# A change to a kernel

A Trainium2 kernel in raw Bass. Each change is traced through the code before it is run; then its result is given, and at the end why.

## The inputs

From the reference program:

~~~python
kernel_name = 'mk_adaln_ffn_d1_seqx_r4_ae4c08'
~~~

The reference program's inputs, by name, type and shape:

~~~text
x: float32 [2, 1024, 256]
itok_BxS_0_999: int32 [2, 1024]
itok_BxS_0_4: int32 [2, 1024]
cond_512: float32 [2, 128]
cond_64: float32 [2, 64]
fside_Bx32_0: float32 [2, 32]
mask_BxS_ik0: int32 [2, 1024]
L0_cond_pw_g: float32 [250, 256]
L0_cond_pw_b: float32 [250, 256]
L0_cond_cp_g: float32 [5, 256]
L0_cond_cp_b: float32 [5, 256]
L0_cond_tm_g: float32 [5, 256]
L0_cond_tm_b: float32 [5, 256]
L0_cond_ms_g: float32 [3, 256]
L0_cond_ms_b: float32 [3, 256]
L0_cond_mem_W1: float32 [128, 256]
L0_cond_mem_b1: float32 [256]
L0_cond_mem_W2: float32 [256, 256]
L0_cond_mem_b2: float32 [256]
L0_cond_mem_g: float32 [256]
L0_cond_mem_be: float32 [256]
L0_cond_noi_W1: float32 [64, 256]
L0_cond_noi_b1: float32 [256]
L0_cond_noi_W2: float32 [256, 256]
L0_cond_noi_b2: float32 [256]
L0_cond_noi_g: float32 [256]
L0_cond_noi_be: float32 [256]
L0_cond_res_W1: float32 [32, 256]
L0_cond_res_b1: float32 [256]
L0_cond_res_W2: float32 [256, 256]
L0_cond_res_b2: float32 [256]
L0_cond_res_g: float32 [256]
L0_cond_res_be: float32 [256]
L0_cond_int_W1: float32 [1536, 256]
L0_cond_int_b1: float32 [256]
L0_cond_int_W2: float32 [256, 256]
L0_cond_int_b2: float32 [256]
L0_cond_int_g: float32 [256]
L0_cond_int_be: float32 [256]
L0_cond_aw: float32 [6]
L0_ffn_Wg: float32 [8, 256]
L0_ffn_W1: float32 [8, 512, 256]
L0_ffn_b1: float32 [8, 512]
L0_ffn_A1: float32 [8, 16, 256]
L0_ffn_B1: float32 [8, 512, 16]
L0_ffn_W2: float32 [8, 256, 512]
L0_ffn_b2: float32 [8, 256]
L0_ffn_A2: float32 [8, 16, 512]
L0_ffn_B2: float32 [8, 256, 16]
L0_ffn_W3: float32 [8, 512, 256]
L0_ffn_b3: float32 [8, 512]
L0_ffn_A3: float32 [8, 16, 256]
L0_ffn_B3: float32 [8, 512, 16]
~~~

## The kernel

This version passes the check below. Parts that the changes do not touch are left out, as marked.

~~~python
from collections import namedtuple
from contextlib import ExitStack
import numpy as np
import concourse.bass as bass
from concourse import mybir
F32 = mybir.dt.float32
F16 = mybir.dt.float16
BF16 = mybir.dt.bfloat16
I32 = mybir.dt.int32
U32 = mybir.dt.uint32
ALU = mybir.AluOpType
ACT = mybir.ActivationFunctionType
AX_X = mybir.AxisListType.X
P = 128
T, D, H, E, R, K = 2048, 256, 512, 8, 16, 2
DC, HC = D // P, H // P
TILES = T // P
KB = 2
BT = KB * P
NB = T // BT
NBATCH = 2
SLOT_TILES = (T * K) // P + E - 1
PAD = P
WE = 2 * D * H // P + D * H // P
HALF = 512
HALVES = WE // HALF
LA13, LB, LA2 = slice(0, 2 * D), slice(2 * D, 2 * D + 2 * H + D), slice(2 * D + 2 * H + D, 3 * D + 3 * H)
LORA = LA2.stop
LK13 = 2 * D + 2 * H
BE = 2 * H + D
WSCALE = 64.0
EPS = 1e-5
NKIND = 3
ROWS = 96
# ... lines 35 to 37 left out
NET = NET_W2 + 3 * DC * D
ds = bass.ds
def build(nc, a, out):
    with ExitStack() as ctx:
        def sb(name, shape, dt):
            return ctx.enter_context(nc.sbuf_tensor(name, shape, dt))
        def psum(name, shape, dt=F32):
            return ctx.enter_context(nc.psum_tensor(name, shape, dt))
        S = namedtuple("Semaphores", SEMAPHORES)(*[ctx.enter_context(nc.semaphore(n)) for n in SEMAPHORES.split()])
        u_rows = nc.dram_tensor("u_rows", (T, 2 * D), F16, kind="Internal").ap()
        lora_d = nc.dram_tensor("lora_d", (E, 3, R, LORA), F16, kind="Internal").ap()
        w_hi = sb("w_hi", [P, E * WE], F16)
        w_lo = sb("w_lo", [P, E * WE], F16)
# ... lines 51 to 53 left out
        before = sb("before", [P, P], F16)
# ... lines 55 to 62 left out
        region = sb("region", [P, REGION], F32)
        at = [0]
        def part(words, dt=F32):
            v = region[:, at[0]:at[0] + words]
            at[0] += words
            return v if dt == F32 else v.bitcast(dt)
# ... lines 69 to 77 left out
        norm_rows = norm_flat.rearrange("p (k d) -> p k d", k=3)
# ... lines 79 to 88 left out
        c_sb = c_flat.rearrange("p (k d) -> p k d", k=KB)
# ... lines 90 to 99 left out
        c_st, c_mv = small[:, 32:44], small[:, 44:48].rearrange("p (k n) -> p k n", k=KB)
        x_ve, x_rs = small[:, 48:50], small[:, 50:52]
        h_ve, h_rs = small[:, 52:54], small[:, 54:56]
        c_ve, c_rs = small[:, 56:58], small[:, 58:60]
# ... lines 104 to 154 left out
        y_gated = [part(D) for _ in range(2)]
        gather_now = [part(1, I32) for _ in range(2)]
        scatter_now = [part(1, I32) for _ in range(2)]
        slot_rows = part(SLOT_TILES * 2, I32).rearrange("p (i n) -> p i n", n=2)
        slot_gate = part(SLOT_TILES)
        tile_expert = part(SLOT_TILES, I32)
        NC_ = K * TILES
# ... lines 162 to 196 left out
        def after(engine, semaphore, count):
            if not isinstance(count, int) or count > 0:
                engine.wait_ge(semaphore, count)
        def before_plain(engine, semaphore, count):
            engine.wait_ge(semaphore, count)
            if not isinstance(count, int):
                engine.sem_inc(S.passed, 1)
        def experts_of(engine, i):
            if isinstance(i, int):
                first, n = max(i - 2, 0), min(i + 2, SLOT_TILES) - max(i - 2, 0)
            else:
                first, n = i - 2, 4
            _, e = nc.values_load_multi_w_load_instructions(tile_expert[0:1, ds(first, n)], engines=(engine,),
                                                            min_val=0, max_val=E - 1,
                                                            skip_runtime_bounds_check_because="1 to E experts have "
                                                            "started at any tile, and it is their count less one")
            missing = 2 - i if isinstance(i, int) and i < 2 else 0
            return [None] * missing + list(e) + [None] * 4
        @block.sync
        def _(sp):
# ... lines 217 to 224 left out
            sp.dma_start(int_w1[:, 4:10, :], w1_v[:, 4:10, :]).then_inc(S.w1x_in, 16)
            sp.dma_start(xt_v[:, 2 * KB:3 * KB, :], x_v[:, 2 * KB:3 * KB, :]).then_inc(S.x_third, 16)
            sp.dma_start(net, a.net).then_inc(S.net_in, 16)
            sp.dma_start(net_rows[0:NBATCH, :], a.net_rows.partition_broadcast(NBATCH)).then_inc(S.net_rows_in, 16)
            xT_v = a.xT.rearrange("(c p) t -> p c t", p=P)
            sp.dma_start(xT[:, :, 0:2 * BT], xT_v[:, :, 0:2 * BT]).then_inc(S.xT_first, 16)
            def load_weights(e, parts):
                for p in parts:
                    w = (a.W1T, a.W3T, a.W2T)[p]
                    after(sp, S.w_sum, (e - 1) * HALVES + 2 * p + 2)
                    sp.dma_start(w_stage[p], w[ds(e * P, P), :]).then_inc((S.w1s_in, S.w3s_in, S.w2s_in)[p], 16)
            def load_lora(e, columns, used):
                sp.wait_ge(S.lora_ps, (e - 1) * HALVES + used)
                sp.dma_start(lora_k[0:3 * R, columns], lora_rows[ds(e * 3 * R, 3 * R), columns]
                             ).then_inc(S.lora_k13_in if used == 4 else S.lora_k2_in, 16)
            def store_rows(b):
                after(sp, S.u_lo, b + 1)
                sp.dma_start(u_rows[ds(b * BT, BT), :].rearrange("(k p) n -> p k n", p=P),
                             u_split).then_inc(S.u_out, 16)
            def load_expert(e, rows):
                load_weights(e, (0,))
                load_lora(e, slice(0, LK13), 4)
                load_weights(e, (1,))
                if rows:
                    store_rows(e - 2)
                load_lora(e, slice(LK13, LORA), 6)
                load_weights(e, (2,))
# ... lines 252 to 263 left out
            sp.dma_start(int_w2g, a.int_w2g.rearrange("(c p) n -> p c n", p=P)).then_inc(S.int_w2_in, 16)
            sp.dma_start(norm_flat, a.norm_rows.partition_broadcast(P)).then_inc(S.norm_in, 16)
            for src, parts in ((lora_h, high), (lora_l, low)):
                for q, columns in parts:
# ... lines 268 to 278 left out
            sp.wait_ge(S.lg, NB)
            sp.wait_ge(S.u_lo, NB)
            sp.wait_ge(S.w_lo, E * HALVES)
            sp.wait_ge(S.u_out, 16 * NB)
            sp.dma_start(biases, a.biases.partition_broadcast(P)).then_inc(S.biases_in, 16)
# ... lines 284 to 286 left out
        def _(pool):
# ... lines 288 to 301 left out
            def gather_path(b):
                if not isinstance(b, int) or b:
                    pool.wait_ge(S.h_pre, b)
                n = b + 1
                pool.tensor_copy(path_now, path_ids[:, ds(b * KB, KB)]).then_inc(S.path_now, 1)
                before_plain(pool, S.path_now, n)
                for k in range(KB):
                    pool.indirect_dma_start(pw_rows[:, k, :], None, a.path_tab,
                                            bass.IndirectOffsetOnAxis(ap=path_now[:, k:k + 1], axis=0)
                                            ).then_inc(S.path_in, 16)
            def rstd(mv, ve, rs, mv_ready, n, shifted, done, count):
                pool.wait_ge(mv_ready, n)
                pool.tensor_tensor(ve, mv, eps_sb[0:rs.shape[0], 0:rs.shape[1]], ALU.add).then_inc(shifted, 1)
                pool.wait_ge(shifted, count)
                pool.tensor_tensor(rs, ve, minus_half[0:rs.shape[0], 0:rs.shape[1]], ALU.pow).then_inc(done, 1)
            def rstd_x(b):
                rstd(x_mv[:, :, 1], x_ve, x_rs, S.x_mv, (b + 1) * KB, S.x_ve, S.x_rstd, b + 1)
            def rstd_h(b):
                rstd(h_mv[:, :, 1], h_ve, h_rs, S.h_mv, (b + 1) * KB, S.h_ve, S.h_rstd, b + 1)
            def rstd_c(b):
                rstd(c_mv[:, :, 1], c_ve, c_rs, S.c_mv, (b + 1) * KB, S.c_ve, S.c_rstd, b + 1)
            def low_part(e, h):
                n = e * HALVES + h
                pool.wait_ge(S.w_hi, n + 1)
                pool.tensor_tensor(w_lo[:, ds(e * WE + h * HALF, HALF)], w_full[h % 3],
                                   w_hi[:, ds(e * WE + h * HALF, HALF)], ALU.subtract).then_inc(S.w_lo, 1)
            def scale_u(b):
                pool.wait_ge(S.chat, (b + 1) * KB)
                after(pool, S.uT_ps, b)
                after(pool, S.u_lo, b)
                g = norm_rows[:, 1:2, :].to_broadcast([P, KB, D])
                be = norm_rows[:, 2:3, :].to_broadcast([P, KB, D])
                pool.tensor_tensor(u, c_sb, g, ALU.mult).then_inc(S.u_scaled, 1)
                pool.wait_ge(S.u_scaled, b + 1)
                pool.tensor_tensor(u, u, be, ALU.add).then_inc(S.u, 1)
            pool.wait_ge(S.ids_in, 16)
            gather_path(0)
            pool.iota(iota_p[:, :], [[1, P]], base=0, channel_multiplier=0,
                      allow_small_or_imprecise_dtypes=True).then_inc(S.const, 1)
            pool.iota(iota_e[:, :], [[1, E]], base=0, channel_multiplier=0,
                      allow_small_or_imprecise_dtypes=True).then_inc(S.const, 1)
            pool.iota(iota_s[:, :], [[1, SLOT_TILES]], base=0, channel_multiplier=0,
                      allow_small_or_imprecise_dtypes=True).then_inc(S.const, 1)
            pool.iota(token1[:, :, :], [[0, K], [P, TILES]], base=1, channel_multiplier=1,
                      allow_small_or_imprecise_dtypes=True).then_inc(S.const, 1)
            pool.iota(pad_row[:, :], [[0, 1]], base=T + 1, channel_multiplier=1,
                      allow_small_or_imprecise_dtypes=True).then_inc(S.const, 1)
            pool.memset(ones16[:, :], 1.0).then_inc(S.const, 1)
            rstd_x(0)
            rstd_h(0)
            gather_path(1)
            rstd_x(1)
            pool.wait_ge(S.lora_hi, 2)
            for half in (slice(0, LORA // 2), slice(LORA // 2, LORA)):
                pool.tensor_tensor(lora_l[:, half], lora_f[:, half], lora_h[:, half], ALU.subtract).then_inc(S.lora_lo, 1)
            rstd_h(1)
            gather_path(2)
            def block_of(b, first=False, norms=True, paths=True):
                if not first:
                    rstd_c(b - 1)
                low_part(b, 0)
                if first:
                    rstd(mlp_mv[0:NBATCH, :, 1], v_ve[0:NBATCH, :], v_rs[0:NBATCH, :], S.v_mv, 3, S.v_ve, S.v_rstd, 1)
                else:
                    scale_u(b - 1)
                if norms:
                    rstd_x(b + 2)
                low_part(b, 1)
                low_part(b, 2)
                if norms:
                    rstd_h(b + 2)
                low_part(b, 3)
                if paths:
                    gather_path(b + 3)
                low_part(b, 4)
                low_part(b, 5)
            block_of(0, first=True)
            block_of(1)
            with pool.Fori(2, NB - 3) as b:
                block_of(b)
            block_of(NB - 3, paths=False)
            block_of(NB - 2, norms=False, paths=False)
            block_of(NB - 1, norms=False, paths=False)
            rstd_c(NB - 1)
            scale_u(NB - 1)
            def gather_rows(i, h, v):
                after(pool, (S.rowsT_ps0, S.rowsT_ps1)[v], h)
                n = i + 1
                pool.tensor_copy(gather_now[v], slot_rows[:, ds(i, 1), 0]).then_inc(S.gather_now, 1)
                before_plain(pool, S.gather_now, n)
                pool.indirect_dma_start(rows_in[v], None, u_rows,
                                        bass.IndirectOffsetOnAxis(ap=gather_now[v], axis=0)
                                        ).then_inc((S.rows0, S.rows1)[v], 16)
            def add_rows(i, h, v):
                after(pool, (S.added1, S.added0)[v], 16 * (h + v))
                n = i + 1
                pool.tensor_copy(scatter_now[v], slot_rows[:, ds(i, 1), 1]).then_inc(S.scatter_now, 1)
                pool.wait_ge(S.scatter_now, n)
                before_plain(pool, S.y_gated, n)
                pool.indirect_dma_start(out, bass.IndirectOffsetOnAxis(ap=scatter_now[v], axis=0),
                                        y_gated[v], None, compute_op=ALU.add
                                        ).then_inc((S.added0, S.added1)[v], 16)
            pool.wait_ge(S.u_out, 16 * NB)
            pool.wait_ge(S.slot_rows, 2)
            pool.wait_ge(S.out_in, 32)
            ahead = 5
# ... lines 408 to 422 left out
        def _(act):
            act.dma_start(aw_sb, a.aw.partition_broadcast(P)).then_inc(S.aw_in, 16)
            act.dma_start(gain_f, a.gains).then_inc(S.gain_in, 16)
            act.dma_start(shift_Z, a.shiftZ.rearrange("(c p) k r -> p c k r", p=P)).then_inc(S.shift_in, 16)
            act.dma_start(lora_f, a.lora).then_inc(S.lora_in, 16)
            act.wait_ge(S.aw_max, 1)
            act.activation(aw_e, aw_sb, ACT.Exp, bias=aw_m, accum_out=aw_s).then_inc(S.aw_exp, 1)
# ... lines 430 to 436 left out
            for k in range(3):
                for c in range(DC):
                    act.activation(mlp_h[:, k, c, :], ps_lora[:, (k * DC + c) * 2:(k * DC + c) * 2 + 2], ACT.Silu,
                                   bias=mlp_b1[:, k, c:c + 1]).then_inc(S.mlp_h, 1)
            def high_part(e, h):
                n = e * HALVES + h
                act.wait_ge(S.w_sum, n + 1)
                act.copy(w_hi[:, ds(e * WE + h * HALF, HALF)], w_full[h % 3]).then_inc(S.w_hi, 1)
            def copy_T(b):
                act.wait_ge(S.xT_ps, b + 1)
                after(act, S.prod_s, b)
                act.copy(xhT, ps_xT[:, :]).then_inc(S.xhT, 1)
                act.wait_ge(S.hT_ps, b + 1)
                after(act, S.prod_h, b)
                act.copy(hhT, ps_hT[:, :]).then_inc(S.hhT, 1)
            def hidden(b):
                act.wait_ge(S.l1_ps, b + 1)
                after(act, S.l2_ps, b)
                for c in range(DC):
                    act.activation(zT[:, c, :], ps_l1[:, c * BT:(c + 1) * BT], ACT.Silu,
                                   bias=bias_blk[:, ds(b * DC + c, 1)]).then_inc(S.zT, 1)
            def u_high(b):
                act.wait_ge(S.u, b + 1)
                after(act, S.u_out, 16 * b)
                act.copy(u_split[:, :, 0:D], u).then_inc(S.u_hi, 1)
            def copy_uT(b):
                act.wait_ge(S.uT_ps, b + 1)
                after(act, S.lg_ps, b)
                act.copy(uT_sb, ps_u[:, :]).then_inc(S.uT, 1)
            copy_T(0)
            def block_of(b, first=False, last=False):
                high_part(b, 0)
                if not last:
                    copy_T(b + 1)
                high_part(b, 1)
                if not first:
                    u_high(b - 1)
                high_part(b, 2)
                if first:
                    act.wait_ge(S.bias_blk, DC * NBATCH)
                hidden(b)
                if not first:
                    copy_uT(b - 1)
                for h in range(3, HALVES):
                    high_part(b, h)
            block_of(0, first=True)
            block_of(1)
            with act.Fori(2, NB - 1) as b:
                block_of(b)
            block_of(NB - 1, last=True)
            u_high(NB - 1)
            copy_uT(NB - 1)
            act.wait_ge(S.gap, 1)
            act.activation(e2, gap, ACT.Exp).then_inc(S.e2, 1)
            def copy_rowsT(i, v):
                act.wait_ge((S.rowsT_ps0, S.rowsT_ps1)[v], i[1] + 1)
                after(act, S.h3_ps, i[0] - 1)
                act.copy(rowsT[v], ps_rowsT[v]).then_inc(S.rowsT, 1)
            def silu_of(i, v):
                act.wait_ge(S.h1, i[0] + 1)
                act.activation(silu_sb[v], h1_sb[v], ACT.Silu).then_inc(S.silu, 1)
            def gT_high(i, v):
                act.wait_ge(S.gT_ps, i[0] + 1)
                after(act, S.y_ps, i[0] - 1)
                act.copy(gT_hi[v], ps_gT[:, :]).then_inc(S.gT_hi, 1)
            def gated(i, v):
                act.wait_ge(S.y, i[0] + 1)
                after(act, (S.added0, S.added1)[v], 16 * i[1])
                act.activation(y_gated[v], y_sb[v], ACT.Copy, scale=slot_gate[:, ds(i[0], 1)]).then_inc(S.y_gated, 1)
            def step(i, h, v, peeled=False):
                n = SLOT_TILES
                if not peeled or i + 1 < n:
                    copy_rowsT((i + 1, h + v), 1 - v)
                if not peeled or 1 <= i <= n:
                    gT_high((i - 1, h - 1 + v), 1 - v)
                if not peeled or i < n:
                    silu_of((i, h), v)
                if not peeled or 2 <= i:
                    gated((i - 2, h - 1), v)
            act.wait_ge(S.slot_gate, 1)
            copy_rowsT((0, 0), 0)
            for i in range(4):
# ... lines 519 to 526 left out
        def _(dve):
            mul, add, sub = ALU.mult, ALU.add, ALU.subtract
            def norm_x(b):
                n = (b + 1) * KB
                for k in range(KB):
                    dve.bn_stats(x_st[:, 6 * k:6 * k + 6], x_tok[:, ds((b * KB + k) * D, D)]).then_inc(S.x_st, 1)
                before_plain(dve, S.x_st, n)
                for k in range(KB):
                    dve.bn_aggr(x_mv[:, k, :], x_st[:, 6 * k:6 * k + 6]).then_inc(S.x_mv, 1)
            def norm_h(b):
                n = (b + 1) * KB
                dve.wait_ge(S.x_rstd, b + 1)
                after(dve, S.xT_ps, b)
                for k in range(KB):
                    dve.tensor_scalar(xh[:, k, :], x_tok[:, ds((b * KB + k) * D, D)], x_mv[:, k, 0:1],
                                      x_rs[:, k:k + 1], sub, mul).then_inc(S.xhat, 1)
                dve.wait_ge(S.xhat, (b + 1) * KB)
                dve.wait_ge(S.path_in, (b + 1) * KB * 16)
                after(dve, S.hT_ps, b)
                dve.tensor_tensor(hh, xh, pw_rows[:, :, 0:D], mul).then_inc(S.h_scaled, 1)
                dve.wait_ge(S.h_scaled, b + 1)
                dve.tensor_tensor(hh, hh, pw_rows[:, :, D:], add).then_inc(S.h_pre, 1)
                dve.wait_ge(S.h_pre, b + 1)
                for k in range(KB):
                    dve.bn_stats(h_st[:, 6 * k:6 * k + 6], hh[:, k, :]).then_inc(S.h_st, 1)
                before_plain(dve, S.h_st, n)
                for k in range(KB):
                    dve.bn_aggr(h_mv[:, k, :], h_st[:, 6 * k:6 * k + 6]).then_inc(S.h_mv, 1)
            def finish_h(b):
                dve.wait_ge(S.h_rstd, b + 1)
                for k in range(KB):
                    dve.tensor_scalar(hh[:, k, :], hh[:, k, :], h_mv[:, k, 0:1], h_rs[:, k:k + 1],
                                      sub, mul).then_inc(S.hhat, 1)
            def products_x(b):
                dve.wait_ge(S.xhT, b + 1)
                dve.wait_ge(S.gt_ps, b + 1)
                after(dve, S.l1_ps, b)
                dve.tensor_tensor(prod_t, xhT, ps_g0[:, :], mul).then_inc(S.prod_t, 1)
                dve.wait_ge(S.gs_ps, b + 1)
                dve.tensor_tensor(prod_s, xhT, ps_g1[:, :], mul).then_inc(S.prod_s, 1)
            def products_h(b):
                dve.wait_ge(S.hhT, b + 1)
                dve.wait_ge(S.gh_ps, b + 1)
                dve.tensor_tensor(prod_h, hhT, ps_g0[:, :], mul).then_inc(S.prod_h, 1)
            def second_layer(b):
                n = (b + 1) * KB
                dve.wait_ge(S.l2_ps, b + 1)
                after(dve, S.u_scaled, b)
                dve.tensor_tensor(c_sb, ps_l2[:, :].rearrange("p (k d) -> p k d", k=KB),
                                  norm_rows[:, 0:1, :].to_broadcast([P, KB, D]), add).then_inc(S.c, 1)
                dve.wait_ge(S.c, b + 1)
                for k in range(KB):
                    dve.bn_stats(c_st[:, 6 * k:6 * k + 6], c_sb[:, k, :]).then_inc(S.c_st, 1)
                before_plain(dve, S.c_st, n)
                for k in range(KB):
                    dve.bn_aggr(c_mv[:, k, :], c_st[:, 6 * k:6 * k + 6]).then_inc(S.c_mv, 1)
            def norm_c(b):
                dve.wait_ge(S.c_rstd, b + 1)
                for k in range(KB):
                    dve.tensor_scalar(c_sb[:, k, :], c_sb[:, k, :], c_mv[:, k, 0:1], c_rs[:, k:k + 1],
                                      sub, mul).then_inc(S.chat, 1)
            def u_low(b):
                dve.wait_ge(S.u_hi, b + 1)
                dve.tensor_tensor(u_split[:, :, D:], u, u_split[:, :, 0:D], sub).then_inc(S.u_lo, 1)
            def top_two(b):
                n = (b + 1) * KB
                dve.wait_ge(S.lg_ps, b + 1)
                after(dve, S.top_e, b * 2)
                dve.tensor_copy(lg_sb, ps_u[:, 0:KB * E]).then_inc(S.lg, 1)
                before_plain(dve, S.lg, b + 1)
                for k in range(KB):
                    dve.max(top_now[:, k * 8:(k + 1) * 8], lg_sb[:, k * E:(k + 1) * E]).then_inc(S.top, 1)
                before_plain(dve, S.top, n)
                for k in range(KB):
                    dve.max_index(top_e_now[:, k * 8:(k + 1) * 8], top_now[:, k * 8:(k + 1) * 8],
                                  lg_sb[:, k * E:(k + 1) * E]).then_inc(S.top_i, 1)
# ... lines 603 to 605 left out
            def merge(e, h):
                n = e * HALVES + h
                dve.wait_ge(S.lora_ps, n + 1)
                dve.wait_ge((S.w1s_in, S.w3s_in, S.w2s_in)[h // 2], (e + 1) * 16)
                after(dve, S.w_lo, n - 2)
                dve.scalar_tensor_tensor(w_full[h % 3], w_stage[h // 2][:, (h % 2) * HALF:(h % 2 + 1) * HALF],
                                         WSCALE, ps_lora[:, :], mul, add).then_inc(S.w_sum, 1)
            def split_table(kinds, n):
                dve.wait_ge(S.gain_s, 3 + n)
                dve.tensor_copy(gain_tab[:, kinds, :], gain_f[:, kinds, :]).then_inc(S.tab, 1)
                dve.wait_ge(S.tab, 5 * n + 1)
                dve.tensor_tensor(gain_r[:, kinds, :], gain_f[:, kinds, :], gain_tab[:, kinds, :], sub).then_inc(S.tab, 1)
                dve.wait_ge(S.tab, 5 * n + 2)
                dve.tensor_copy(gain_tab[32:64, kinds, :], gain_r[32:64, kinds, :]).then_inc(S.tab, 1)
                dve.tensor_copy(gain_h[:, kinds, :], gain_r[:, kinds, :]).then_inc(S.tab, 1)
                dve.wait_ge(S.tab, 5 * n + 4)
                dve.tensor_tensor(gain_tab[64:96, kinds, :], gain_r[64:96, kinds, :], gain_h[64:96, kinds, :], sub).then_inc(S.tab, 1)
            dve.wait_ge(S.aw_in, 16)
            dve.tensor_reduce(aw_m, aw_sb, AX_X, ALU.max, negate=True).then_inc(S.aw_max, 1)
# ... lines 625 to 634 left out
            dve.wait_ge(S.mixw, 1)
            dve.tensor_scalar(mixw, aw_e, aw_r, None, mul).then_inc(S.mixw, 1)
            dve.wait_ge(S.mixw, 2)
            dve.wait_ge(S.gain_in, 16)
            for k, w in enumerate((0, 1, 5)):
                dve.tensor_scalar(gain_f[:, k, :], gain_f[:, k, :], mixw[0:ROWS, w:w + 1], None, mul).then_inc(S.gain_s, 1)
            dve.wait_ge(S.shift_in, 16)
            for k, w in enumerate((0, 1, 5)):
                dve.tensor_scalar(shift_Z[:, :, k, :], shift_Z[:, :, k, :], mixw[:, w:w + 1], None, mul).then_inc(S.shift_z, 1)
            norm_h(0)
            dve.wait_ge(S.onehot_ids_in, 16)
# ... lines 646 to 653 left out
            dve.wait_ge(S.w1x_in, 16)
            dve.tensor_scalar(wx, int_w1[:, 4:6, :], mixw[:, 2:3], None, mul).then_inc(S.wx, 1)
            for n in (3, 4):
                dve.wait_ge(S.wx, n - 2)
                dve.scalar_tensor_tensor(wx, int_w1[:, 2 * n:2 * n + 2, :], mixw[:, n:n + 1], wx, mul, add).then_inc(S.wx, 1)
            products_x(0)
            products_h(0)
# ... lines 661 to 663 left out
            def networks_add():
                dve.wait_ge(S.mlp_o_ps, 1)
                dve.wait_ge(S.net_rows_in, 16)
                dve.tensor_tensor(v[:, 0:2, :], ps_u[0:NBATCH, :].rearrange("p (k n) -> p k n", k=2),
                                  mlp_b2[0:NBATCH, 0:2, :], add).then_inc(S.v, 1)
                dve.tensor_tensor(v[:, 2, :], ps_l2[0:NBATCH, 0:D], mlp_b2[0:NBATCH, 2, :], add).then_inc(S.v, 1)
                dve.wait_ge(S.v, 2)
                for k in range(3):
                    dve.bn_stats(mlp_st[0:NBATCH, k, :], v[:, k, :]).then_inc(S.v_st, 1)
                dve.wait_ge(S.v_st, 3)
                for k in range(3):
                    dve.bn_aggr(mlp_mv[0:NBATCH, k, :], mlp_st[0:NBATCH, k, :]).then_inc(S.v_mv, 1)
            def networks_norm():
                dve.wait_ge(S.v_rstd, 1)
                for k in range(3):
                    dve.tensor_scalar(v[:, k, :], v[:, k, :], mlp_mv[0:NBATCH, k, 0:1], v_rs[0:NBATCH, k:k + 1],
                                      sub, mul).then_inc(S.v, 1)
                dve.wait_ge(S.v, 5)
                dve.tensor_tensor(v, v, mlp_g[0:NBATCH, :, :], mul).then_inc(S.v, 1)
                dve.wait_ge(S.v, 6)
                dve.tensor_tensor(v, v, mlp_be[0:NBATCH, :, :], add).then_inc(S.v, 1)
                dve.wait_ge(S.v, 7)
                for k in range(3):
                    dve.tensor_scalar(v[:, k, :], v[:, k, :], mixw[0:NBATCH, 2 + k:3 + k], None, mul).then_inc(S.v, 1)
                dve.wait_ge(S.vT_ps, 1)
                dve.tensor_copy(mlp_vT, ps_l2[:, D:D + 12].rearrange("p (k b) -> p k b", b=NBATCH)).then_inc(S.vT, 1)
                dve.wait_ge(S.bias_ps, 1)
                for bat in range(NBATCH):
                    for c in range(DC):
                        n = NB // NBATCH
                        dst = bias_blk.rearrange("p (b c) -> p b c", c=DC)[:, bat * n:(bat + 1) * n, c]
                        src = ps_u[:, c * NBATCH + bat:c * NBATCH + bat + 1].to_broadcast([P, n])
                        dve.tensor_scalar(dst, src, int_b1[:, c:c + 1], None, add).then_inc(S.bias_blk, 1)
            def block_of(b, first=False, norms=True, last=False):
                if not first:
                    second_layer(b - 1)
                merge(b, 0)
                if first:
                    networks_add()
                    dve.wait_ge(S.x_third, 16)
                else:
                    norm_c(b - 1)
                if norms:
                    norm_x(b + 2)
                merge(b, 1)
                if first:
                    networks_norm()
                if norms:
                    norm_h(b + 2)
                merge(b, 2)
                if not first:
                    u_low(b - 1)
                if not last:
                    products_x(b + 1)
                merge(b, 3)
                if not last:
                    products_h(b + 1)
                if norms:
                    finish_h(b + 2)
                merge(b, 4)
                if not first:
                    top_two(b - 1)
                merge(b, 5)
            block_of(0, first=True)
            dve.wait_ge(S.x_rest, 16)
            dve.wait_ge(S.norm_in, 16)
            block_of(1)
            with dve.Fori(2, NB - 2) as b:
                block_of(b)
            block_of(NB - 2, norms=False)
            block_of(NB - 1, norms=False, last=True)
            second_layer(NB - 1)
            norm_c(NB - 1)
# ... lines 737 to 741 left out
            dve.wait_ge(S.top_e, 2 * NB)
            dve.wait_ge(S.w_lo, E * HALVES)
            dve.wait_ge(S.u_out, 16 * NB)
            ie = iota_e[:, :].unsqueeze(1).to_broadcast([P, TILES, E])
            for k in range(K):
                dve.tensor_tensor(chosen[:, k, :, :], ie, tope3[:, :, k:k + 1].to_broadcast([P, TILES, E]),
                                  ALU.is_equal).then_inc(S.chosen, 1)
            dve.memset(picked[:, TILES, :], 0.0).then_inc(S.picked, 1)
            dve.tensor_tensor(gap, top3[:, :, 1], top3[:, :, 0], sub).then_inc(S.gap, 1)
            dve.wait_ge(S.chosen, 2)
            dve.tensor_tensor(picked[:, 0:TILES, :], chosen[:, 0, :, :], chosen[:, 1, :, :], add).then_inc(S.picked, 1)
            dve.wait_ge(S.e2, 1)
            dve.tensor_scalar(den, e2, 1.0, None, add).then_inc(S.gate, 1)
            dve.wait_ge(S.gate, 1)
            dve.reciprocal(gate[:, 0, :], den).then_inc(S.gate, 1)
            dve.wait_ge(S.gate, 2)
            dve.tensor_tensor(gate[:, 1, :], gate[:, 0, :], e2, mul).then_inc(S.gate, 1)
            dve.wait_ge(S.gate, 3)
            dve.tensor_copy(gate_h, gate).then_inc(S.gate, 1)
            dve.wait_ge(S.gate, 4)
            dve.tensor_tensor(gate_f, gate, gate_h, sub).then_inc(S.gate, 1)
            dve.wait_ge(S.place_ps, 1)
            counts = ps_l1[:, 0:(TILES + 1) * E].rearrange("p (j e) -> p j e", e=E)
            dve.tensor_scalar(tiles_i, counts[:, TILES, :], float(P - 1), None, add).then_inc(S.tiles, 1)
            dve.wait_ge(S.tiles, 1)
            dve.tensor_scalar(tiles_i, tiles_i, 7, None, ALU.logical_shift_right).then_inc(S.tiles, 1)
            dve.wait_ge(S.tiles, 2)
            dve.tensor_tensor(tri_f, before8[:, :, :], tiles_i.unsqueeze(1).to_broadcast([P, E, E]), mul).then_inc(S.tiles, 1)
            dve.wait_ge(S.tiles, 3)
            dve.tensor_reduce(first_tile, tri_f, AX_X, add).then_inc(S.tiles, 1)
            dve.wait_ge(S.tiles, 4)
            dve.scalar_tensor_tensor(place, first_tile.unsqueeze(1).to_broadcast([P, TILES, E]), float(P),
                                     counts[:, 0:TILES, :], mul, add).then_inc(S.place, 1)
            dve.wait_ge(S.place, 1)
            for k in range(K):
                dve.tensor_tensor(place2[:, k, :, :], chosen[:, k, :, :], place, mul).then_inc(S.place, 1)
            dve.wait_ge(S.place, 3)
            dve.tensor_reduce(slot_f.rearrange("p (n o) -> p n o", o=1), place2.rearrange("p k j e -> p (k j) e"),
                              AX_X, add).then_inc(S.place, 1)
            dve.wait_ge(S.place, 4)
            dve.tensor_copy(slot_i, slot_f).then_inc(S.place, 1)
# ... lines 783 to 789 left out
            dve.tensor_tensor(in_tile, iota_s[:, :].unsqueeze(1).to_broadcast([P, NC_, SLOT_TILES]),
                              slot_tile_f.unsqueeze(2).to_broadcast([P, NC_, SLOT_TILES]), ALU.is_equal).then_inc(S.in_tile, 1)
            dve.wait_ge(S.in_tile, 1)
            dve.wait_ge(S.gate, 5)
            for n, val in enumerate((token1[:, :, :], gate_h, gate_f)):
                vv = val.rearrange("p k j -> p (k j)").unsqueeze(2).to_broadcast([P, NC_, SLOT_TILES])
                dve.tensor_tensor(tile_val[:, :, n, :], in_tile, vv, mul).then_inc(S.tile_val, 1)
            for n in range(NC_):
                dve.tensor_scalar(col_hot[:, n, :], iota_p[:, :], slot_col_f[:, n:n + 1], None,
                                  ALU.is_equal).then_inc(S.col_hot, 1)
            dve.tensor_tensor(started, first_tile.unsqueeze(1).to_broadcast([P, SLOT_TILES, E]),
                              iota_s[:, :].unsqueeze(2).to_broadcast([P, SLOT_TILES, E]), ALU.is_le).then_inc(S.started, 1)
            dve.wait_ge(S.started, 1)
            dve.tensor_reduce(started_n, started, AX_X, add).then_inc(S.started, 1)
            dve.wait_ge(S.started, 2)
            dve.tensor_scalar(tile_expert, started_n, -1.0, None, add).then_inc(S.tile_expert, 1)
            dve.wait_ge(S.slots_ps, 1)
            dve.tensor_copy(slot_v, ps_l2[:, 0:3 * SLOT_TILES].rearrange("p (v s) -> p v s", v=3)).then_inc(S.slot_v, 1)
            dve.wait_ge(S.slot_v, 1)
            dve.tensor_scalar(slot_rows[:, :, 0], slot_v[:, 0, :], -1.0, 0.0, add, ALU.max).then_inc(S.slot_rows, 1)
            dve.tensor_scalar(empty, slot_v[:, 0, :], 0.0, pad_row[:, 0:1], ALU.is_equal, mul).then_inc(S.slot_v, 1)
            dve.tensor_tensor(slot_gate, slot_v[:, 1, :], slot_v[:, 2, :], add).then_inc(S.slot_gate, 1)
            dve.wait_ge(S.slot_v, 2)
            dve.scalar_tensor_tensor(slot_rows[:, :, 1], slot_v[:, 0, :], -1.0, empty, add, add).then_inc(S.slot_rows, 1)
            inv = 1.0 / WSCALE
            def h1_of(i, v, at):
                dve.wait_ge(S.h1_ps, i + 1)
                after(dve, S.silu, i - 1)
                dve.scalar_tensor_tensor(h1_sb[v], ps_h1[v][:, :], inv, biases[:, ds(at, H)], mul, add).then_inc(S.h1, 1)
            def g_of(i, v, at):
                dve.wait_ge(S.h3_ps, i + 1)
                dve.scalar_tensor_tensor(h3_sb[v], ps_h3[v][:, :], inv, biases[:, ds(at + H, H)], mul, add).then_inc(S.h3, 1)
                dve.wait_ge(S.h3, i + 1)
                dve.wait_ge(S.silu, i + 1)
                after(dve, S.gT_ps, i - 1)
                dve.tensor_tensor(g_sb[v], h3_sb[v], silu_sb[v], mul).then_inc(S.g, 1)
            def gT_low(i, v):
                dve.wait_ge(S.gT_hi, i + 1)
                dve.tensor_tensor(gT_lo[v], ps_gT[:, :], gT_hi[v], sub).then_inc(S.gT_lo, 1)
            def y_of(i, v, at):
                dve.wait_ge(S.y_ps, i + 1)
                after(dve, S.y_gated, i - 1)
                dve.scalar_tensor_tensor(y_sb[v], ps_y[:, 0:D], inv, biases[:, ds(at + 2 * H, D)], mul, add).then_inc(S.y, 1)
            def step(i, v, expert, expert2, peeled=False):
                n = SLOT_TILES
                if not peeled or 1 <= i <= n:
                    gT_low(i - 1, 1 - v)
                if not peeled or i < n:
                    h1_of(i, v, expert * BE)
                    g_of(i, v, expert * BE)
                if not peeled or 2 <= i:
                    y_of(i - 2, v, expert2 * BE)
            def pair(i, peeled=False):
                e = experts_of(mybir.EngineType.DVE, i)
                for v in range(2):
                    if not peeled or i + v < SLOT_TILES + 2:
                        step(i + v, v, e[2 + v], e[v], peeled)
# ... lines 847 to 856 left out
        def _(pe):
            def transpose_T(b):
                for src, ready, freed, dst, done in ((xh, S.xhat, S.xhT, ps_xT, S.xT_ps),
                                                     (hh, S.hhat, S.hhT, ps_hT, S.hT_ps)):
                    pe.wait_ge(ready, (b + 1) * KB)
                    after(pe, freed, b)
                    for k in range(KB):
                        for c in range(DC):
                            last = pe.transpose(dst[:, c * BT + k * P:c * BT + (k + 1) * P],
                                                src[:, k, c * P:(c + 1) * P], ident[:, :])
                    last.then_inc(done, 1)
            def gains(b, kind, dst, freed, n, done):
                after(pe, freed, n)
                for c in range(DC):
                    last = pe.matmul(dst[:, c * BT:(c + 1) * BT], gain_tab[:, kind, c * P:(c + 1) * P],
                                     onehot[:, ds(b * BT, BT)], start=True, stop=True)
                last.then_inc(done, 1)
            def lora(e, h):
                n = e * HALVES + h
                if isinstance(e, int) and e == 0:
                    pe.wait_ge(S.lora_k0_in, 16 * 7)
                elif h in (0, 4):
                    pe.wait_ge(S.lora_k13_in if h == 0 else S.lora_k2_in, 16 * e)
                after(pe, S.w_sum, n)
                if h < 4:
                    a0, b0 = (h // 2) * D + (h % 2) * P, LB.start + (h // 2) * H
                    last = pe.matmul(ps_lora[:, :], lora_k[0:3 * R, a0:a0 + P], lora_k[0:3 * R, b0:b0 + H],
                                     start=True, stop=True)
                else:
                    for c in range(2):
                        a0, b0 = LA2.start + ((h % 2) * 2 + c) * P, LB.start + 2 * H
                        last = pe.matmul(ps_lora[:, c * D:(c + 1) * D], lora_k[0:3 * R, a0:a0 + P],
                                         lora_k[0:3 * R, b0:b0 + D], start=True, stop=True)
                last.then_inc(S.lora_ps, 1)
            def layer1(b, c, between):
# ... lines 892 to 902 left out
                        last = pe.matmul(o, int_w1[:, w + n, hid], prod[:, n * BT:(n + 1) * BT],
                                         start=False, stop=(w == 0 and n == DC - 1))
                    if w == 2:
                        between()
                if c == DC - 1:
                    last.then_inc(S.l1_ps, 1)
            def layer2(b):
                pe.wait_ge(S.zT, (b + 1) * DC)
                after(pe, S.c, b)
                for k in range(KB):
                    for c in range(DC):
                        last = pe.matmul(ps_l2[:, k * D:(k + 1) * D], zT[:, c, k * P:(k + 1) * P], int_w2[:, c, :],
                                         start=(c == 0), stop=(c == DC - 1))
                last.then_inc(S.l2_ps, 1)
            def transpose_u(b):
                pe.wait_ge(S.u, b + 1)
                after(pe, S.lg, b)
                for n in range(KB * DC):
                    last = pe.transpose(ps_u[:, n * P:(n + 1) * P], u[:, n // DC, (n % DC) * P:(n % DC + 1) * P],
                                        ident[:, :])
                last.then_inc(S.uT_ps, 1)
            def logits(b):
                pe.wait_ge(S.uT, b + 1)
                for k in range(KB):
                    for c in range(DC):
                        last = pe.matmul(ps_u[:, k * E:(k + 1) * E], uT_sb[:, (k * DC + c) * P:(k * DC + c + 1) * P],
                                         wgT[:, c, :], start=(c == 0), stop=(c == DC - 1))
                last.then_inc(S.lg_ps, 1)
            def gains_ts(b):
                gains(b, 1, ps_g0, S.prod_h, b, S.gt_ps)
                gains(b, 2, ps_g1, S.prod_s, b, S.gs_ps)
            def gains_h(b):
                gains(b, 0, ps_g0, S.prod_t, b + 1, S.gh_ps)
# ... lines 936 to 956 left out
            def networks_layer2():
                for k in range(3):
                    o = ps_u[0:NBATCH, k * D:(k + 1) * D] if k < 2 else ps_l2[0:NBATCH, 0:D]
                    for c in range(DC):
                        last = pe.matmul(o, mlp_h[:, k, c, :], mlp_w2[:, k, c, :], start=(c == 0), stop=(c == DC - 1))
                last.then_inc(S.mlp_o_ps, 1)
# ... lines 963 to 975 left out
            def block_of(b, first=False, last=False):
                if first:
                    pe.wait_ge(S.mlp_h, 6)
                layer1(b, 0, lambda: lora(b, 0))
                if first:
                    networks_layer2()
                if not last:
                    transpose_T(b + 1)
                    gains_ts(b + 1)
                layer1(b, 1, lambda: lora(b, 1))
                if first:
                    networks_bias()
                lora(b, 2)
                if not first:
                    transpose_u(b - 1)
                if not last:
                    gains_h(b + 1)
                lora(b, 3)
                layer2(b)
                lora(b, 4)
                if not first:
                    logits(b - 1)
                lora(b, 5)
            block_of(0, first=True)
            block_of(1)
            pe.wait_ge(S.xT_rest, 16)
            with pe.Fori(2, NB - 1) as b:
                block_of(b)
            block_of(NB - 1, last=True)
            transpose_u(NB - 1)
            logits(NB - 1)
            pe.wait_ge(S.const_d, 2)
            pe.wait_ge(S.const, 10)
            pe.wait_ge(S.picked, 2)
            o = ps_l1[:, 0:(TILES + 1) * E].rearrange("p (j e) -> p j e", e=E)
            for j in range(TILES):
                pe.matmul(o[:, j + 1:, :], ones16[:, :], picked[:, j:j + 1, :].to_broadcast([P, TILES - j, E]),
                          start=(j == 0), stop=False, skip_group_check=True)
            last = pe.matmul(o, before[:, :], picked, start=False, stop=True, skip_group_check=True)
# ... lines 1015 to 1021 left out
            def rows_T(i, h, v):
                pe.wait_ge((S.rows0, S.rows1)[v], 16 * (h + 1))
                after(pe, S.rowsT, i - 1)
                for n in range(2 * DC):
                    last = pe.transpose(ps_rowsT[v][:, n * P:(n + 1) * P], rows_in[v][:, n * P:(n + 1) * P], ident16[:, :])
                last.then_inc((S.rowsT_ps0, S.rowsT_ps1)[v], 1)
            def first_layer(i, v, at):
                pe.wait_ge(S.rowsT, i + 1)
                for w, bank_, freed, done in ((0, ps_h1[v], S.h1, S.h1_ps), (DC * H, ps_h3[v], S.h3, S.h3_ps)):
                    after(pe, freed, i - 1)
                    passes = [(part_, c, w_) for c in range(DC) for part_, w_ in ((0, w_hi), (0, w_lo), (DC, w_hi))]
                    for n, (part_, c, w_) in enumerate(passes):
                        last = pe.matmul(bank_[:, :], rowsT[v][:, (part_ + c) * P:(part_ + c + 1) * P],
                                         w_[:, ds(at + (w + c * H), H)], start=(n == 0), stop=(n == len(passes) - 1))
                    last.then_inc(done, 1)
            def g_T(i, v):
                pe.wait_ge(S.g, i + 1)
                after(pe, S.gT_lo, i)
                for n in range(HC):
                    last = pe.transpose(ps_gT[:, n * P:(n + 1) * P], g_sb[v][:, n * P:(n + 1) * P], ident[:, :])
                last.then_inc(S.gT_ps, 1)
            def second_layer(i, v, at):
                pe.wait_ge(S.gT_lo, i + 1)
                after(pe, S.y, i)
                passes = [(g_, c, w_) for c in range(HC) for g_, w_ in ((gT_hi, w_hi), (gT_hi, w_lo), (gT_lo, w_hi))]
                for n, (g_, c, w_) in enumerate(passes):
                    last = pe.matmul(ps_y[:, 0:D], g_[v][:, c * P:(c + 1) * P], w_[:, ds(at + (2 * DC * H + c * D), D)],
                                     start=(n == 0), stop=(n == len(passes) - 1))
                last.then_inc(S.y_ps, 1)
            def step(i, h, v, expert, expert2, peeled=False):
                n = SLOT_TILES
                if not peeled or i < n:
                    first_layer(i, v, expert * WE)
                if not peeled or i + 1 < n:
                    rows_T(i + 1, h + v, 1 - v)
                if not peeled or 1 <= i <= n:
                    g_T(i - 1, 1 - v)
                if not peeled or 2 <= i:
                    second_layer(i - 2, v, expert2 * WE)
            def pair(i, h, peeled=False):
                e = experts_of(mybir.EngineType.PE, i)
                for v in range(2):
                    if not peeled or i + v < SLOT_TILES + 2:
                        step(i + v, h, v, e[2 + v], e[v], peeled)
            pe.wait_ge(S.tile_expert, 1)
            pe.wait_ge(S.w_lo, E * HALVES)
            rows_T(0, 0, 0)
            pair(0, 0, peeled=True)
            pair(2, 1, peeled=True)
            turns = (SLOT_TILES - 5) // 2
            with pe.Fori(2, 2 + turns) as m:
                pair(m * 2, m)
            for i in range(4 + 2 * turns, SLOT_TILES + 2, 2):
                pair(i, i // 2, peeled=True)
SEMAPHORES = """
ids_in x_first aw_in onehot_ids_in w1_in w1x_in x_rest net_in net_rows_in xT_first xT_rest int_w2_in norm_in out_in lora_scaled w1s_in w3s_in w2s_in x_third lora_k0_in lora_k13_in lora_k2_in
u_out biases_in added0 added1 const0 const path_now path_in x_ve h_ve c_ve v_ve x_rstd h_rstd c_rstd v_rstd
w_sum w_hi w_lo u_scaled u gather_now rows0 rows1 scatter_now y_gated slot_rows slot_gate
aw_max aw_exp shift_in gain_in lora_in lora_hi lora_lo lora_d_out mlp_h_ps mlp_h xT_ps hT_ps
prod_t prod_s prod_h xhT hhT l1_ps l2_ps zT u_hi u_lo uT_ps uT lg_ps lg bias_blk gap e2 rowsT_ps0 rowsT_ps1
rowsT h1_ps h3_ps h1 h3 silu gT_ps gT_hi gT_lo g y_ps y
x_st x_mv xhat h_scaled h_pre h_st h_mv hhat gt_ps gs_ps gh_ps c c_st c_mv chat top top_i top_e
const_d row16 onehot mixw shift_z gain_s wx shift_ps tab mlp_o_ps v v_st v_mv vT_ps vT bias_ps
chosen picked gate place_ps tiles place in_tile tile_val col_hot started tile_expert slots_ps slot_v
lora_ps passed
"""
REGION = 27808
def kernel(**inputs):
    import concourse.bacc as _bacc
    from concourse.bass_utils import run_bass_kernel_spmd as _run
    i = {k.replace("L0_cond_", "").replace("L0_ffn_", ""): np.asarray(v) for k, v in inputs.items()}
    f = np.ascontiguousarray
    def by_chunk(w):
        e, r, n = w.shape
        return f(w.reshape(e, r // P, P, n).transpose(0, 2, 1, 3).reshape(e * P, -1))
    x = f(i["x"].reshape(T, D))
    er = lambda w: w.reshape(E * R, -1)
    arrays = {
        "x": x, "xT": f(x.T),
        "path_ids": f(i["itok_BxS_0_999"].reshape(TILES, P).T),
        "onehot_ids": f(np.tile(np.repeat(np.stack([i["itok_BxS_0_4"].reshape(T), i["mask_BxS_ik0"].reshape(T)]),
# ... lines 1103 to 1132 left out
    aps = {k: nc.dram_tensor(f"in_{k}", v.shape, mybir.dt.from_np(v.dtype), kind="ExternalInput").ap()
           for k, v in arrays.items()}
    out = nc.dram_tensor("out_rows", (T + PAD, D), F32, kind="ExternalOutput").ap()
# ... lines 1136 to 1140 left out
~~~

## The check

Each version is built for the chip and then run in the instruction-level simulator with its race detector on. The run must end, and the outputs must be finite and agree with the reference within bounds. A version can fail by a data race, a semaphore race, a deadlock, NaN or inf, wrong values, a read of memory that it has not written, or a refusal by the build. The simulator fills memory that was never written with NaN and refuses most reads of bytes that still belong to an earlier tile. The race detector takes semaphore waits and drains, with what follows from them, as order. Queue order serves between TensorE's matmuls and transposes, except in the row-tile case below; on another engine it does not order a compute instruction's write after an earlier compute instruction's read, whatever the distance. It also counts as data races, when nothing orders them, two engines on one PSUM bank and 32-partition quadrant, reads included; two matmuls from different row tiles of one tiling mode into one bank and quadrant; and two Pool instructions in which different Q7 cores both read or both write the same 16 partitions, the cores being counted from each operand's start partition. A wait on an engine's compute instruction covers its earlier compute instructions. Most reads of SBUF or PSUM bytes last written under another tensor's name are refused, padding included.

## Change 1, to the kernel above

~~~diff
--- before.py
+++ after.py
@@ -325,15 +325,6 @@
                 pool.wait_ge(S.w_hi, n + 1)
                 pool.tensor_tensor(w_lo[:, ds(e * WE + h * HALF, HALF)], w_full[h % 3],
                                    w_hi[:, ds(e * WE + h * HALF, HALF)], ALU.subtract).then_inc(S.w_lo, 1)
-            def scale_u(b):
-                pool.wait_ge(S.chat, (b + 1) * KB)
-                after(pool, S.uT_ps, b)
-                after(pool, S.u_lo, b)
-                g = norm_rows[:, 1:2, :].to_broadcast([P, KB, D])
-                be = norm_rows[:, 2:3, :].to_broadcast([P, KB, D])
-                pool.tensor_tensor(u, c_sb, g, ALU.mult).then_inc(S.u_scaled, 1)
-                pool.wait_ge(S.u_scaled, b + 1)
-                pool.tensor_tensor(u, u, be, ALU.add).then_inc(S.u, 1)
             pool.wait_ge(S.ids_in, 16)
             gather_path(0)
             pool.iota(iota_p[:, :], [[1, P]], base=0, channel_multiplier=0,
@@ -359,17 +350,15 @@
             def block_of(b, first=False, norms=True, paths=True):
                 if not first:
                     rstd_c(b - 1)
+                if norms:
+                    rstd_x(b + 2)
                 low_part(b, 0)
                 if first:
                     rstd(mlp_mv[0:NBATCH, :, 1], v_ve[0:NBATCH, :], v_rs[0:NBATCH, :], S.v_mv, 3, S.v_ve, S.v_rstd, 1)
-                else:
-                    scale_u(b - 1)
-                if norms:
-                    rstd_x(b + 2)
                 low_part(b, 1)
-                low_part(b, 2)
                 if norms:
                     rstd_h(b + 2)
+                low_part(b, 2)
                 low_part(b, 3)
                 if paths:
                     gather_path(b + 3)
@@ -383,7 +372,6 @@
             block_of(NB - 2, norms=False, paths=False)
             block_of(NB - 1, norms=False, paths=False)
             rstd_c(NB - 1)
-            scale_u(NB - 1)
             def gather_rows(i, h, v):
                 after(pool, (S.rowsT_ps0, S.rowsT_ps1)[v], h)
                 n = i + 1
@@ -456,7 +444,7 @@
                     act.activation(zT[:, c, :], ps_l1[:, c * BT:(c + 1) * BT], ACT.Silu,
                                    bias=bias_blk[:, ds(b * DC + c, 1)]).then_inc(S.zT, 1)
             def u_high(b):
-                act.wait_ge(S.u, b + 1)
+                act.wait_ge(S.u, (b + 1) * KB)
                 after(act, S.u_out, 16 * b)
                 act.copy(u_split[:, :, 0:D], u).then_inc(S.u_hi, 1)
             def copy_uT(b):
@@ -471,10 +459,10 @@
                 high_part(b, 1)
                 if not first:
                     u_high(b - 1)
-                high_part(b, 2)
                 if first:
                     act.wait_ge(S.bias_blk, DC * NBATCH)
                 hidden(b)
+                high_part(b, 2)
                 if not first:
                     copy_uT(b - 1)
                 for h in range(3, HALVES):
@@ -571,7 +559,6 @@
             def second_layer(b):
                 n = (b + 1) * KB
                 dve.wait_ge(S.l2_ps, b + 1)
-                after(dve, S.u_scaled, b)
                 dve.tensor_tensor(c_sb, ps_l2[:, :].rearrange("p (k d) -> p k d", k=KB),
                                   norm_rows[:, 0:1, :].to_broadcast([P, KB, D]), add).then_inc(S.c, 1)
                 dve.wait_ge(S.c, b + 1)
@@ -581,10 +568,16 @@
                 for k in range(KB):
                     dve.bn_aggr(c_mv[:, k, :], c_st[:, 6 * k:6 * k + 6]).then_inc(S.c_mv, 1)
             def norm_c(b):
+                dve.wait_ge(S.c_mv, (b + 1) * KB)
+                after(dve, S.uT_ps, b)
+                for k in range(KB):
+                    dve.scalar_tensor_tensor(c_sb[:, k, :], c_sb[:, k, :], c_mv[:, k, 0:1], norm_rows[:, 1, :],
+                                             sub, mul).then_inc(S.chat, 1)
+                dve.wait_ge(S.chat, (b + 1) * KB)
                 dve.wait_ge(S.c_rstd, b + 1)
                 for k in range(KB):
-                    dve.tensor_scalar(c_sb[:, k, :], c_sb[:, k, :], c_mv[:, k, 0:1], c_rs[:, k:k + 1],
-                                      sub, mul).then_inc(S.chat, 1)
+                    dve.scalar_tensor_tensor(u[:, k, :], c_sb[:, k, :], c_rs[:, k:k + 1], norm_rows[:, 2, :],
+                                             mul, add).then_inc(S.u, 1)
             def u_low(b):
                 dve.wait_ge(S.u_hi, b + 1)
                 dve.tensor_tensor(u_split[:, :, D:], u, u_split[:, :, 0:D], sub).then_inc(S.u_lo, 1)
@@ -697,27 +690,28 @@
             def block_of(b, first=False, norms=True, last=False):
                 if not first:
                     second_layer(b - 1)
+                else:
+                    dve.wait_ge(S.x_third, 16)
+                if norms:
+                    norm_x(b + 2)
                 merge(b, 0)
                 if first:
                     networks_add()
-                    dve.wait_ge(S.x_third, 16)
                 else:
                     norm_c(b - 1)
-                if norms:
-                    norm_x(b + 2)
                 merge(b, 1)
                 if first:
                     networks_norm()
                 if norms:
                     norm_h(b + 2)
+                if not last:
+                    products_x(b + 1)
                 merge(b, 2)
+                if not last:
+                    products_h(b + 1)
                 if not first:
                     u_low(b - 1)
-                if not last:
-                    products_x(b + 1)
                 merge(b, 3)
-                if not last:
-                    products_h(b + 1)
                 if norms:
                     finish_h(b + 2)
                 merge(b, 4)
@@ -915,7 +909,7 @@
                                          start=(c == 0), stop=(c == DC - 1))
                 last.then_inc(S.l2_ps, 1)
             def transpose_u(b):
-                pe.wait_ge(S.u, b + 1)
+                pe.wait_ge(S.u, (b + 1) * KB)
                 after(pe, S.lg, b)
                 for n in range(KB * DC):
                     last = pe.transpose(ps_u[:, n * P:(n + 1) * P], u[:, n // DC, (n % DC) * P:(n % DC + 1) * P],
@@ -988,13 +982,13 @@
                 lora(b, 2)
                 if not first:
                     transpose_u(b - 1)
+                layer2(b)
                 if not last:
                     gains_h(b + 1)
                 lora(b, 3)
-                layer2(b)
-                lora(b, 4)
                 if not first:
                     logits(b - 1)
+                lora(b, 4)
                 lora(b, 5)
             block_of(0, first=True)
             block_of(1)
@@ -1076,7 +1070,7 @@
 SEMAPHORES = """
 ids_in x_first aw_in onehot_ids_in w1_in w1x_in x_rest net_in net_rows_in xT_first xT_rest int_w2_in norm_in out_in lora_scaled w1s_in w3s_in w2s_in x_third lora_k0_in lora_k13_in lora_k2_in
 u_out biases_in added0 added1 const0 const path_now path_in x_ve h_ve c_ve v_ve x_rstd h_rstd c_rstd v_rstd
-w_sum w_hi w_lo u_scaled u gather_now rows0 rows1 scatter_now y_gated slot_rows slot_gate
+w_sum w_hi w_lo u gather_now rows0 rows1 scatter_now y_gated slot_rows slot_gate
 aw_max aw_exp shift_in gain_in lora_in lora_hi lora_lo lora_d_out mlp_h_ps mlp_h xT_ps hT_ps
 prod_t prod_s prod_h xhT hhT l1_ps l2_ps zT u_hi u_lo uT_ps uT lg_ps lg bias_blk gap e2 rowsT_ps0 rowsT_ps1
 rowsT h1_ps h3_ps h1 h3 silu gT_ps gT_hi gT_lo g y_ps y
~~~

### Trace

**Step 1. Hunks in order.**
- Pool: `scale_u` is removed, with its waits on `S.chat`, `S.uT_ps`, `S.u_lo` and `S.u_scaled`.
- Pool `block_of`: `rstd_x(b + 2)` moves before `low_part(b, 0)`, and `rstd_h(b + 2)` before `low_part(b, 2)`. The tail `scale_u` goes.
- Act: `u_high` waits `S.u >= (b+1)*KB`. `hidden(b)` moves before `high_part(b, 2)`.
- DVE `second_layer`: the wait on `S.u_scaled` goes (it guarded `c_sb`).
- DVE `norm_c`: two passes of `scalar_tensor_tensor`, c_sb to c_sb, then c_sb to u; it increments `S.chat` and `S.u` twice each.
- DVE `block_of`: `norm_x` moves before merge 0, `products_x` before merge 2, `products_h` before `u_low`. The `x_third` wait moves up.
- PE: `transpose_u` takes the new count. `layer2` precedes `gains_h`, and `logits` precedes `lora(b, 4)`.
- `u_scaled` leaves the semaphore list.

**Step 2. Values and legality of `norm_c`.** The first pass gives (c - mean) * norm_rows[:,1], the second multiplies by `c_rs` and adds norm_rows[:,2]. The old code gave ((c - mean)*rs)*g + be, so only rounding differs. Each operand is [128,256] with a [128,1] scalar in SBUF. All start at partition 0, so the different-quadrant hazard for two SBUF inputs does not arise. `merge` already uses this instruction after a register-count wait. DVE needs `norm_rows` loaded: `dve.wait_ge(S.norm_in, 16)` stands before `block_of(1)`, which holds the first `norm_c(0)`.

**Step 3. Does the DVE order its own accesses in `norm_c`?** The Trainium skill's Vector engine page says the DRAIN does not make a same-engine read-after-write safe. `c_mv` comes from `bn_aggr`, and `wait_ge(S.c_mv, (b+1)*KB)` covers it: 2 at b=0, 8 at b=3, 16 at b=7. That wait also covers the `bn_stats` reads of c_sb before the in-place write. The second pass reads c_sb after `S.chat >= (b+1)*KB`, and `c_rs` after `S.c_rstd >= b+1`. All four edges close.

**Step 4. Can `second_layer(b)` overwrite c_sb while the second pass of `norm_c(b-1)` reads it?** The removed wait guarded the Pool reader; the reader is now the DVE, and queue order is not enough. Between them lies `u_low(b-1)`, with `wait_ge(S.u_hi, b)`. Act increments that after `wait_ge(S.u, b*KB)`, so both u instructions have completed, including their c_sb reads. At b=1, u_hi=1 implies u=2; at b=7, u_hi=7 implies u=14. This holds without norms too.

**Step 5. Can `norm_c(b)` overwrite u too early?** There are three readers of block b-1.
- PE: `after(dve, S.uT_ps, b)` stands before the passes.
- Act: `u_low(b-1)` earlier on DVE waited `u_hi >= b`.
- DVE: `u_low(b-1)` itself reads u, and the `S.u_lo` wait is gone. Does anything cover it? `second_layer(b)` issues its c_sb write after `u_low(b-1)` and then does `wait_ge(S.c, b+1)`. A wait on that instruction covers earlier DVE ones. `S.c_mv` and `S.chat` cover it again.

For b=0 there is no earlier user of u in the printed lines. Its allocation is left out.

**Step 6. Counts of `S.u`.** The DVE adds 2 per block. `u_high(0)` wants 2, `u_high(7)` wants 16, and `transpose_u` the same. All increments are from one engine in order, so no partial mixture meets a wait. The printed lines show no other user, and no `u_scaled` is left in them.

**Step 7. Statistics moved early.** `norm_x(b+2)` writes x_st and x_mv. `norm_h(b+1)`, in the previous block, waited `x_rstd >= b+2`, so Pool's x_mv read and the older `bn_aggr` are done, and its `xhat` wait covers the DVE's x_mv and x_rs reads. Pool's `rstd_x(b+2)` waits `x_mv >= (b+3)*KB`, behind those DVE reads. Data: `norm_x(2)` follows the moved `x_third` wait, and `norm_x(3)` follows `x_rest`. The position of `norm_h(1)` is left out, but PE's block 0 needs its xhat, so the pre-loop part must have it.
For c, `c_rs` is rewritten after `c_mv` reaches the next count, which lies behind `norm_c(b-1)`. For h, `finish_h(b+1)` precedes `norm_h(b+2)` and waited on `h_rstd`.

**Step 8. Deadlock, middle block b=3.** Merge n waits `w_lo >= n-2`; `lora` n waits `w_sum >= n`.
- DVE: second_layer(2) has l2_ps 3 from PE block 2. norm_x(5) is free. merge 18 needs lora 18 and w_lo 16. norm_c(2) needs c_rstd 3, at the head of Pool's block, and uT_ps 2 from block 2. merge 19 needs lora 19, behind transpose_T(4) and gains_ts(4), whose inputs came in DVE block 2.
- norm_h(5) needs x_rstd 6, now ahead of low 18, and path_in of block 5, gathered in Pool block 2. products_x(4) needs l1_ps 4 and xhT 5; Act reaches copy_T(4) after merge 18. merge 20 follows.
- products_h(4) needs gh_ps 5. PE now has layer2(3) before it, so does zT wait on anything later? Act's hidden(3) needs high 19 (merge 19), u_high(2) with S.u=6 and u_out=32, and l1_ps 4. `store_rows(1)` belongs to SP's e=3 and needs u_lo 2, from block 2. hidden no longer needs merge 20. layer2 also needs c=3, done. gains_h needs prod_t 5, already issued. No cycle.
- u_low(2) needs u_hi 3. merge 21 needs w_lo 19. finish_h(5) needs h_rstd 6 behind low 19 (merge 19). logits(2) needs uT 3: Act copies after high 20, merge 20 done. merges 22 and 23 need w_lo 20 and 21, available.

**Step 9. First and last block.** At b=0 Pool takes rstd_x(2), low 0, then `v_mv >= 3` from `networks_add` after merge 0. `networks_norm` follows merge 1 and v_rstd. Act waits `bias_blk` 4 before hidden(0), and DVE produces those before merge 2, so no loop. The body of `networks_bias` is left out; its place on PE is unchanged. At b=6 and 7 the absent norms only remove waits. In block 7, transpose_u(6), layer2(7), lora 45 and logits(6) each have their input. The tail has rstd_c(7) against norm_c(7). `top_two`'s tail call is left out.

**Step 10. PSUM and accumulation.** Is ps_l2 free for the earlier layer2? `after(pe, S.c, b)` covers the DVE read, and at b=0 the `bias_blk` to zT chain covers the vT read. `gains_h` rewrites ps_g0 after prod_t b+2, the next gains_ts after prod_h. ps_u goes uT_ps, uT, lg_ps, lg as before. Act's zT write waits `l2_ps >= b`. prod_t, prod_s and prod_h are rewritten behind `l1_ps >= b+1`, since products_h still follows products_x.

**Step 11. Late phase.** SP loads `biases` after lg=8, u_lo=8 and u_out=128. u_lo covers the DVE's last reads of c_sb, norm_rows and c_rs, and lg covers PE's. Pool no longer touches u, so dropping its waits exposes none of those accesses. Its gathers still wait for `u_out` and `slot_rows`.

**Step 12. Weighing.** No fault was found. The riskiest new access is the DVE's u write over `u_low`'s read, closed by `dve.wait_ge(S.c, b + 1)`; next is the c_sb reuse, closed by `dve.wait_ge(S.u_hi, b + 1)` in the prior block. What remains is aliasing in left-out lines and the changed rounding ahead of expert selection. The forecast is a pass.

Verdict before the run: it passes the check (chance of passing: 88 in 100).

### Result

The version passed the check.

## Why change 1 passed

A near version failed with a data race:

~~~text
RaceCondition: Single-core race (core 0)
READ(region) without proper synchronization with prior op WRITE(region) which is DVE instruction #307, but this READ is only synchronized with DVE instructions through #306.
Prior Instruction I-1417 : DVE BNStatsAggregate wait:S[c_st]>=12 out=[dt.float32@region_set+27596:[[27808, 128], [1, 2]]] in=[dt.float32@region_set+27584:[[27808, 128], [1, 6]]]  update:S[c_mv]++1
[cut]
~~~

From that version to this one:

~~~diff
--- before.py
+++ after.py
@@ -569,4 +569,5 @@
                     dve.bn_aggr(c_mv[:, k, :], c_st[:, 6 * k:6 * k + 6]).then_inc(S.c_mv, 1)
             def norm_c(b):
+                dve.wait_ge(S.c_mv, (b + 1) * KB)
                 after(dve, S.uT_ps, b)
                 for k in range(KB):
~~~

`norm_c` could most easily have broken at its new first pass, which reads `c_mv[:, k, 0:1]` before the wait on `S.c_rstd`. Previously that wait covered the read, since Pool's `rstd_c` first waits on `S.c_mv`. Now `dve.wait_ge(S.c_mv, (b + 1) * KB)` does so.

The near version differs only by lacking that line. Its message names the `bn_aggr` with `wait:S[c_st]>=12`, so b=5. The output at 27596 is 12 words after the input at 27584, as `c_mv` follows `c_st` in `small`, so it is the k=0 one. The unnamed reader is likely the k=0 `scalar_tensor_tensor` of `norm_c(5)`. Order reached only #306, likely the last `bn_stats`, through the `c_st` wait.

The code explains why b=5. In blocks 1 to 5, `norm_x(b + 2)` now stands between and its `S.x_st` wait covers the earlier DVE instructions. `block_of(NB - 2, norms=False)` omits it, and `merge(6, 0)` waits on nothing that follows that `bn_aggr`.

The deciding rule, that DVE issue order does not make a same-engine read-after-write safe, comes from the Trainium skill's Vector engine page. The message applies it. The new line also orders this pair on a chip (not run).

The trace in hindsight. The forecast was right. Step 3 decided it: it found that `wait_ge(S.c_mv, (b+1)*KB)` covers the `bn_aggr` results, which is exactly the edge that the near version lacks. Step 12 ranked the `u` and `c_sb` reuse as riskiest; the near version shows that the `c_mv` read needed its own wait. The pass settles, for the simulator, the doubts about aliasing in left-out lines and about the changed rounding before expert selection. Steps 5, 7 and 9 rested in part on left-out lines: the allocation of `u`, the place of `norm_h(1)`, `networks_bias` and the tail call of `top_two`.

To carry over. When a DVE read of a DVE statistic moves ahead of a cross-engine wait that covered it, check for a direct wait on the producer, and trace the peeled blocks where an intervening step, here `norm_x`, is absent.
